# A change to a kernel

A Trainium2 kernel in raw Bass. Each change is traced through the code before it is run; then its result is given, and at the end why.

## The inputs

From the reference program:

~~~python
kernel_name = 'mk_adj_preln_d1_adj_r2_3d62bc'
_drawn_inputs = setup_inputs
def setup_inputs(seed: int=0):
    np.random.seed(seed)
    _w = jnp.asarray
    def _rec_inputs():
        import jax
        import jax.numpy as jnp
        _gk = jax.random.key(seed)
        x = 7.22e-05 + 1 * jax.random.normal(jax.random.fold_in(_gk, 1), (64, 128, 128), jnp.float32)
        _a = jax.random.bernoulli(jax.random.fold_in(_gk, 2), 0.03125, (64, 128, 128))
        _a = jnp.logical_or(_a, jnp.swapaxes(_a, -1, -2))
        _a = jnp.logical_or(_a, jnp.eye(128, dtype=bool))
        _af = _a.astype(jnp.float32)
        adj = _af
        _nm = jnp.ones((64, 128), dtype=bool)
        nodemask = jnp.where(_nm, 1.0, 0.0).astype(jnp.float32)
        return (x, adj, nodemask)
    x, adj, nodemask = _rec_inputs()
    def _L0_gnn_setup():
        import jax, jax.numpy as jnp
        import numpy as np
        B, N, D, C, L = (64, 256, 128, 128, 5)
        EDGE_P = 0.02
        def _gru_cell(m, h, w_ih, w_hh, b_ih, b_hh):
            gi = m @ w_ih.T + b_ih
            gh = h @ w_hh.T + b_hh
            i_r, i_z, i_n = jnp.split(gi, 3, axis=-1)
            h_r, h_z, h_n = jnp.split(gh, 3, axis=-1)
            r = jax.nn.sigmoid(i_r + h_r)
            z = jax.nn.sigmoid(i_z + h_z)
            n = jnp.tanh(i_n + r * h_n)
            return (1.0 - z) * n + z * h
        key = jax.random.key(seed)
        ks = jax.random.split(key, 8)
        x = jax.random.normal(ks[0], (B, N, D), dtype=jnp.float32)
        adj = (jax.random.uniform(ks[1], (B, N, N)) < EDGE_P).astype(jnp.float32)
        mask = jnp.ones((B, N), dtype=jnp.float32)
        s = 1.0 / np.sqrt(C).astype(np.float32)
        weight = jax.random.uniform(ks[2], (L, C, C), minval=-s, maxval=s, dtype=jnp.float32)
        w_ih = jax.random.uniform(ks[3], (3 * C, C), minval=-s, maxval=s, dtype=jnp.float32)
        w_hh = jax.random.uniform(ks[4], (3 * C, C), minval=-s, maxval=s, dtype=jnp.float32)
        b_ih = jax.random.uniform(ks[5], (3 * C,), minval=-s, maxval=s, dtype=jnp.float32)
        b_hh = jax.random.uniform(ks[6], (3 * C,), minval=-s, maxval=s, dtype=jnp.float32)
        return dict(x=x, adj=adj, mask=mask, weight=weight, w_ih=w_ih, w_hh=w_hh, b_ih=b_ih, b_hh=b_hh)
    _L0_gnn_all = _L0_gnn_setup()
    _L0_gnn_in = {k: v for k, v in _L0_gnn_all.items() if k in ('weight', 'w_ih', 'w_hh', 'b_ih', 'b_hh')}
    del _L0_gnn_all
    return {'x': x, 'adj': adj, 'nodemask': nodemask, 'L0_gnn_weight': _L0_gnn_in['weight'], 'L0_gnn_w_ih': _L0_gnn_in['w_ih'], 'L0_gnn_w_hh': _L0_gnn_in['w_hh'], 'L0_gnn_b_ih': _L0_gnn_in['b_ih'], 'L0_gnn_b_hh': _L0_gnn_in['b_hh']}
def setup_inputs(seed=0):
    import zlib
    import numpy as np
    out = dict(_drawn_inputs(seed))
    spreads = {}
    factors = {}
    for name, (base, spread) in spreads.items():
        noise = np.random.default_rng([zlib.crc32(name.encode()), seed]).standard_normal(out[name].shape)
        drawn = base * np.exp(spread * noise) if base else spread * noise
        out[name] = jnp.asarray(drawn.astype(out[name].dtype))
    for name, factor in factors.items():
        out[name] = (out[name] * factor).astype(out[name].dtype)
    return out
~~~

## The kernel

This version passes the check below. Lines that stand in the diff are not repeated here, as marked.

~~~python
from contextlib import ExitStack
import concourse.bass as bass
from concourse import mybir
ALU = mybir.AluOpType
# ... lines 5 to 16 stand in the diff
    B, L = x.shape[0], weight_t.shape[1]
    GROUPS = B // GRAPHS
    WAVES = GROUPS // SLOTS
    ITEMS = L * SLOTS
    V = 2 * GATES * P
    KEPT = (L - 1) * SLOTS
    assert x.shape[1] == P and x.shape[2] == P and GROUPS % SLOTS == 0 and L >= 3 and WAVES >= 2
    x_g = x.rearrange("(g b) n d -> g n b d", b=GRAPHS)
    adj_g = adj.rearrange("(g b) i j -> g i b j", b=GRAPHS)
    out_g = out.rearrange("(g b) n d -> g n b d", b=GRAPHS)
    with ExitStack() as ctx:
        def sb(name, shape, dt=F32):
            return ctx.enter_context(nc.sbuf_tensor(name, shape, dt))
        def bank(name):
            return ctx.enter_context(nc.psum_tensor(name, [P, COLS], F32))
        def sem(name):
            return ctx.enter_context(nc.semaphore(name))
        wt = sb("wt", [P, L, P])
        wih = sb("wih", [P, GATES * P])
        whh = sb("whh", [P, GATES * P])
        whh_hl = sb("whh_hl", [P, V], F32R)
        v_all = sb("v_all", [P, L * V], F32R)
        v_cur = sb("v_cur", [P, V], F32R)
        bih = sb("bih", [P, GATES])
        bhh = sb("bhh", [P, GATES])
# ... lines 42 to 70 stand in the diff
        res_loaded = [sem(f"res_loaded{s}") for s in range(SLOTS)]
        stored = [sem(f"stored{s}") for s in range(SLOTS)]
        zeroed, ident_ready, bias_ready = sem("zeroed"), sem("ident_ready"), sem("bias_ready")
        whh_hi_ready, whh_lo_ready = sem("whh_hi_ready"), sem("whh_lo_ready")
        v_done, v_hi_ready, v_lo_ready = sem("v_done"), sem("v_hi_ready"), sem("v_lo_ready")
        t_done, agg_done = sem("t_done"), sem("agg_done")
        r_done, z_done, hn_done, in_done = sem("r_done"), sem("z_done"), sem("hn_done"), sem("in_done")
        nat_hi_ready, nat_lo_ready = sem("nat_hi_ready"), sem("nat_lo_ready")
        agg_hi_ready, agg_lo_ready = sem("agg_hi_ready"), sem("agg_lo_ready")
        r_ready, z_ready, n_ready = sem("r_ready"), sem("z_ready"), sem("n_ready")
        rhn_ready, pre_n_ready = sem("rhn_ready"), sem("pre_n_ready")
        diff_ready, zdiff_ready, h_ready = sem("diff_ready"), sem("zdiff_ready"), sem("h_ready")
# ... lines 83 to 90 stand in the diff
        def v_part(layer, part):
            return v_all[:, layer * V + part * V // 2:layer * V + (part + 1) * V // 2]
        def graphs(t):
            return t.rearrange("p (b c) -> p b c", b=GRAPHS)
        def item(w, layer, s):
            return w * ITEMS + layer * SLOTS + s
        def kept_before(kind, s):
            return s > 0 if kind == FIRST else kind == MIDDLE or s == 0
        def kept(w, layer, s):
            return w * KEPT + layer * SLOTS + s
        def layers(eng, body):
            def rest(w, after):
                with eng.Fori(1, L - 1) as layer:
                    body(MIDDLE, w, layer, True, True)
                body(LAST, w, L - 1, True, after)
            body(FIRST, 0, 0, False, True)
            with eng.Fori(0, WAVES - 1) as w:
# ... lines 108 to 118 stand in the diff
                return w, s + ahead
            if kind == LAST and after and 0 <= s + ahead - SLOTS < SLOTS:
                return w + 1, s + ahead - SLOTS
            return None
        def takes_x(kind, s, after):
            return (kind == FIRST and s < SLOTS - 1) or (kind == LAST and s == SLOTS - 1 and after)
        block = ctx.enter_context(nc.Block())
        @block.sync
        def _(sp):
            def load(w, s):
                g = w * SLOTS + s
                sp.dma_start(x_in[s][:, :, :], x_g[g]).then_inc(x_loaded[s], DMA)
                sp.dma_start(graphs(adj_in[s][:, :]), adj_g[g]).then_inc(adj_loaded[s], DMA)
            def wave(w, before, after):
                for s in range(SLOTS):
                    g = w * SLOTS + s
                    if before:
                        sp.wait_ge(y_ready, (w - 1) * SLOTS + s + 1)
                    sp.wait_ge(x_loaded[s], (w + 1) * DMA)
# ... lines 138 to 144 stand in the diff
                for s in range(SLOTS):
                    sp.wait_ge(y_ready, w * SLOTS + s + 1)
                    sp.dma_start(out_g[w * SLOTS + s], y[s][:, :, :]).then_inc(stored[s], DMA)
            for s in range(SLOTS):
                load(0, s)
            wave(0, False, True)
            with sp.Fori(1, WAVES - 1) as w:
                wave(w, True, True)
            wave(WAVES - 1, True, False)
            for s in range(SLOTS):
                sp.wait_ge(stored[s], WAVES * DMA)
        @block.tensor
        def _(pe):
            def aggregate(k, s):
                pe.wait_ge(nat_lo_ready, k + 1)
                for b in range(GRAPHS):
                    for part, nat in enumerate((nat_hi[s % 2], nat_lo[s % 2])):
                        last = nc.tensor.matmul(graph(ps_agg, b), graph(nat, b), graph(edges[s], b),
                                                start=(part == 0), stop=(part == 1))
                last.then_inc(agg_done, 1)
            def product(ps, gate, w_hl, hi, lo, start, stop):
                hi_cols, lo_cols = (slice(at, at + P) for at in (gate * P, (GATES + gate) * P))
                nc.tensor.matmul(ps[:, :], w_hl[:, hi_cols], hi[:, :], start=start, stop=False)
                nc.tensor.matmul(ps[:, :], w_hl[:, lo_cols], hi[:, :], start=False, stop=False)
                return nc.tensor.matmul(ps[:, :], w_hl[:, hi_cols], lo[:, :], start=False, stop=stop)
            def output(w, s, k_last):
                pe.wait_ge(h_ready, k_last + 1)
                if not (isinstance(w, int) and w == 0 and s == 0):
                    pe.wait_ge(y_ready, w * SLOTS + s)
                for b in range(GRAPHS):
                    last = nc.tensor.transpose(graph(ps_out, b), graph(hT[s], b), ident[:, :])
                last.then_inc(out_done, 1)
            def body(kind, w, layer, before, after):
                for s in range(SLOTS):
                    k = item(w, layer, s)
                    nxt = (s + 1) % SLOTS
                    has_next = after or s < SLOTS - 1
                    if has_next:
                        if takes_x(kind, s, after):
                            gw, gs = entering(kind, w, s, after, 1)
                            pe.wait_ge(h0_ready, gw * SLOTS + gs + 1)
                        src = h0[nxt % 2] if takes_x(kind, s, after) else hT[nxt]
                        if not takes_x(kind, s, after):
# ... lines 188 to 194 stand in the diff
                    if kind == FIRST:
                        pe.wait_ge(h0T_lo_ready, w * SLOTS + s + 1)
                        if not before and s == 0:
                            pe.wait_ge(whh_lo_ready, 1)
                            pe.wait_ge(v_lo_ready, L)
                    else:
                        pe.wait_ge(h_lo_ready, kept(w, layer - 1, s + 1))
                    if before or s >= 2:
                        pe.wait_ge(r_ready, k - 1)
                    product(ps_r[s % 2], 0, whh_hl, hT_hi[s], hT_lo[s], True, False)
                    if before or s >= 1:
                        pe.wait_ge(z_ready, k)
                    product(ps_z, 1, whh_hl, hT_hi[s], hT_lo[s], True, False)
# ... lines 208 to 216 stand in the diff
                            pe.wait_ge(edges_ready, gw * SLOTS + gs + 1)
                        pe.wait_ge(agg_lo_ready, k + 1)
                        aggregate(k + 1, nxt)
                    else:
                        pe.wait_ge(agg_lo_ready, k + 1)
                    if s == 0:
                        pe.wait_ge(v_cur_ready, w * L + layer + 1)
                    ah, al = agg_hi[s % 2], agg_lo[s % 2]
                    product(ps_r[s % 2], 0, v_cur, ah, al, False, True).then_inc(r_done, 1)
                    product(ps_z, 1, v_cur, ah, al, False, True).then_inc(z_done, 1)
# ... lines 227 to 263 stand in the diff
                if free:
                    act.wait_ge(in_done, k - 1)
                nc.scalar.copy(agg_hi[s % 2][:, :], ps_agg[:, :]).then_inc(agg_hi_ready, 1)
            def tanh(k, s, free):
                act.wait_ge(pre_n_ready, k + 1)
                if free:
                    act.wait_ge(h_ready, k - 1)
                nc.scalar.activation(n_sb[s % 2][:, :], t_sb[s % 2][:, :], ACT.Tanh,
                                     bias=bih[:, 2:3]).then_inc(n_ready, 1)
            def body(kind, w, layer, before, after):
                for s in range(SLOTS):
                    k = item(w, layer, s)
                    nxt, prv = (s + 1) % SLOTS, (s - 1) % SLOTS
# ... lines 277 to 287 stand in the diff
                    if group:
                        relu(*group)
                    if has_next:
                        agg_high(k + 1, nxt, has_prev)
                    act.wait_ge(r_done, k + 1)
                    if before or s >= 2:
                        act.wait_ge(rhn_ready, k - 1)
                    nc.scalar.activation(r_sb[s % 2][:, :], ps_r[s % 2][:, :], ACT.Sigmoid,
                                         bias=bsum[:, 0:1]).then_inc(r_ready, 1)
                    act.wait_ge(z_done, k + 1)
                    if before or s >= 2:
                        act.wait_ge(zdiff_ready, k - 1)
                    nc.scalar.activation(z_sb[s % 2][:, :], ps_z[:, :], ACT.Sigmoid,
                                         bias=bsum[:, 1:2]).then_inc(z_ready, 1)
                    if has_prev and kept_before(kind, s):
                        act.wait_ge(h_ready, k)
                        nc.scalar.copy(hT_hi[prv][:, :], hT[prv][:, :]).then_inc(h_hi_ready, 1)
            act.dma_start(wih[:, :], w_ih_t).then_inc(wih_loaded, DMA)
            act.dma_start(wt[:, :, :], weight_t).then_inc(w_loaded, DMA)
# ... lines 307 to 322 stand in the diff
        def _(dve):
            def edge_matrix(w, s):
                dve.wait_ge(adj_loaded[s], (w + 1) * DMA)
                if not (isinstance(w, int) and w == 0):
                    dve.wait_ge(agg_done, item(w - 1, L - 1, s) + 1)
                nc.vector.tensor_scalar(edges[s][:, :], adj_in[s][:, :], 0.0, None,
                                        ALU.not_equal).then_inc(edges_ready, 1)
            def statistics(w, s):
                g = w * SLOTS + s
                dve.wait_ge(x_loaded[s], (w + 1) * DMA)
                for b in range(GRAPHS):
# ... lines 334 to 370 stand in the diff
                    dve.wait_ge(in_done, k - 1)
                nc.vector.tensor_tensor(agg_lo[s % 2][:, :], ps_agg[:, :], agg_hi[s % 2][:, :].bitcast(F32),
                                        ALU.subtract).then_inc(agg_lo_ready, 1)
            def pre_n(k, s):
                dve.wait_ge(in_done, k + 1)
                dve.wait_ge(rhn_ready, k + 1)
                nc.vector.tensor_tensor(t_sb[s % 2][:, :], ps_in[:, :], t_sb[s % 2][:, :],
                                        ALU.add).then_inc(pre_n_ready, 1)
            def zdiff(k, s):
                dve.wait_ge(diff_ready, k + 1)
                dve.wait_ge(z_ready, k + 1)
                nc.vector.tensor_tensor(d_sb[s % 2][:, :], z_sb[s % 2][:, :], d_sb[s % 2][:, :],
                                        ALU.mult).then_inc(zdiff_ready, 1)
            def output(w, s):
                g = w * SLOTS + s
                dve.wait_ge(out_done, g + 1)
                dve.wait_ge(res_loaded[s], (w + 1) * 2 * DMA)
                if not (isinstance(w, int) and w == 0):
                    dve.wait_ge(stored[s], w * DMA)
                for b in range(GRAPHS):
                    last = nc.vector.scalar_tensor_tensor(out=y[s][:, b, :], in0=graph(ps_out, b),
                                                          scalar=mask_s[s][:, b:b + 1], in1=x_res[s][:, b, :],
                                                          op0=ALU.mult, op1=ALU.add)
                last.then_inc(y_ready, 1)
            def body(kind, w, layer, before, after):
                for s in range(SLOTS):
                    k = item(w, layer, s)
                    nxt, prv = (s + 1) % SLOTS, (s - 1) % SLOTS
                    has_prev, has_next = before or s > 0, after or s < SLOTS - 1
                    if has_prev:
                        pre_n(k - 1, prv)
                    if s == 0:
                        if not before:
# ... lines 404 to 420 stand in the diff
                    if has_prev:
                        zdiff(k - 1, prv)
                    if has_next:
                        agg_low(k + 1, nxt, has_prev)
                    dve.wait_ge(r_ready, k + 1)
                    dve.wait_ge(hn_done, k + 1)
                    if before or s >= 2:
                        dve.wait_ge(n_ready, k - 1)
# ... lines 429 to 493 stand in the diff
    import concourse.bacc as bacc
    from concourse.bass_utils import run_bass_kernel_spmd
    lay = np.ascontiguousarray
    x, adj, nodemask = np.asarray(x), np.asarray(adj), np.asarray(nodemask)
    weight, w_ih, w_hh = np.asarray(L0_gnn_weight), np.asarray(L0_gnn_w_ih), np.asarray(L0_gnn_w_hh)
    b_ih, b_hh = np.asarray(L0_gnn_b_ih), np.asarray(L0_gnn_b_hh)
    arrays = {
        "x": lay(x),
        "adj": lay(adj),
        "mask": lay(nodemask.reshape(-1, GRAPHS, P).transpose(0, 2, 1)),
        "weight_t": lay(weight.transpose(2, 0, 1)),
        "w_ih_t": lay(w_ih.T),
        "w_hh_t": lay(w_hh.T),
        "b_ih": lay(b_ih.reshape(GATES, P).T),
        "b_hh": lay(b_hh.reshape(GATES, P).T),
    }
    nc = bacc.Bacc("TRN2", target_bir_lowering=False, num_devices=1)
    args = [nc.dram_tensor(f"in_{n}", a.shape, mybir.dt.from_np(a.dtype), kind="ExternalInput").ap()
            for n, a in arrays.items()]
    out = nc.dram_tensor("out", x.shape, F32, kind="ExternalOutput").ap()
    gnn_kernel(nc, *args, out)
    r = run_bass_kernel_spmd(nc, [{f"in_{n}": a for n, a in arrays.items()}], core_ids=[0])
    return r.results[0]["out"]
~~~

## The check

Each version is built for the chip and then run in the instruction-level simulator with its race detector on. The run must end, and the outputs must be finite and agree with the reference within bounds. A version can fail by a data race, a semaphore race, a deadlock, NaN or inf, wrong values, a read of memory that it has not written, or a refusal by the build. The simulator fills memory that was never written with NaN and refuses most reads of bytes that still belong to an earlier tile.

## Change 1, to the kernel above

~~~diff
--- before.py
+++ after.py
@@ -5,12 +5,14 @@
 ACT = mybir.ActivationFunctionType
 F32 = mybir.dt.float32
 F32R = mybir.dt.float32r
+F16 = mybir.dt.float16
 P = 128
 GRAPHS = 4
 COLS = GRAPHS * P
 SLOTS = 4
 GATES = 3
 EPS = 1e-5
+NAT_SCALE = 2.0 ** 11
 DMA = 16
 FIRST, MIDDLE, LAST = range(3)
 def gnn_kernel(nc, x, adj, mask, weight_t, w_ih_t, w_hh_t, b_ih, b_hh, out):
@@ -42,29 +44,32 @@
         bsum = sb("bsum", [P, GATES])
         ident = sb("ident", [P, P])
         minus_half = sb("minus_half", [P, GRAPHS])
+        table_in, table_out = sb("table_in", [P, 1]), sb("table_out", [P, 1])
         x_in = [sb(f"x_in{s}", [P, GRAPHS, P]) for s in range(SLOTS)]
         x_res = [sb(f"x_res{s}", [P, GRAPHS, P]) for s in range(SLOTS)]
         mask_s = [sb(f"mask{s}", [P, GRAPHS]) for s in range(SLOTS)]
         adj_in = [sb(f"adj_in{s}", [P, COLS]) for s in range(SLOTS)]
-        edges = [sb(f"edges{s}", [P, COLS], F32R) for s in range(SLOTS)]
+        edges = [sb(f"edges{s}", [P, COLS], F16) for s in range(SLOTS)]
         hT = [sb(f"hT{s}", [P, COLS]) for s in range(SLOTS)]
         hT_hi = [sb(f"hT_hi{s}", [P, COLS], F32R) for s in range(SLOTS)]
         hT_lo = [sb(f"hT_lo{s}", [P, COLS], F32R) for s in range(SLOTS)]
         y = [sb(f"y{s}", [P, GRAPHS, P]) for s in range(SLOTS)]
         def pair(name, dt=F32):
             return [sb(f"{name}{i}", [P, COLS], dt) for i in range(2)]
-        nat_hi, nat_lo = pair("nat_hi", F32R), pair("nat_lo", F32R)
+        nat_hi, nat_lo = pair("nat_hi", F16), pair("nat_lo", F16)
         agg_hi, agg_lo = pair("agg_hi", F32R), pair("agg_lo", F32R)
         r_sb, z_sb, t_sb, n_sb, d_sb = pair("r"), pair("z"), pair("t"), pair("n"), pair("d")
-        normed, h0 = pair("normed"), pair("h0")
+        h0 = pair("h0")
+        centred = [sb(f"centred{s}", [P, GRAPHS, P]) for s in range(SLOTS)]
+        mean = [sb(f"mean{s}", [P, GRAPHS]) for s in range(SLOTS)]
+        rstd = [sb(f"rstd{s}", [P, GRAPHS]) for s in range(SLOTS)]
         stats = sb("stats", [P, GRAPHS, 6])
-        mean, spread, var_sum = (sb(name, [P, GRAPHS]) for name in ("mean", "spread", "var_sum"))
-        var_eps = sb("var_eps", [P, GRAPHS])
-        rstd = sb("rstd", [P, GRAPHS])
+        var_eps = [sb(f"var_eps{s}", [P, GRAPHS]) for s in range(SLOTS)]
+        spread, var_sum = sb("spread", [P, GRAPHS]), sb("var_sum", [P, GRAPHS])
         ps_t, ps_agg, ps_out = bank("ps_t"), bank("ps_agg"), bank("ps_out")
         ps_r = [bank("ps_r0"), bank("ps_r1")]
         ps_z, ps_hn, ps_in = bank("ps_z"), bank("ps_hn"), bank("ps_in")
-        ps_v = [ps_r[0], ps_r[1], ps_z, ps_hn, ps_in]
+        ps_v = [ps_in, ps_hn, ps_z, ps_r[1], ps_out]
         w_loaded, wih_loaded, whh_loaded, b_loaded = sem("w_loaded"), sem("wih_loaded"), sem("whh_loaded"), sem("b_loaded")
         x_loaded = [sem(f"x_loaded{s}") for s in range(SLOTS)]
         adj_loaded = [sem(f"adj_loaded{s}") for s in range(SLOTS)]
@@ -83,8 +88,8 @@
         h_hi_ready, h_lo_ready = sem("h_hi_ready"), sem("h_lo_ready")
         v_cur_ready = sem("v_cur_ready")
         stats_ready, mean_ready, var_ready, rstd_ready = sem("stats_ready"), sem("mean_ready"), sem("var_ready"), sem("rstd_ready")
-        normed_ready, h0_ready, edges_ready = sem("normed_ready"), sem("h0_ready"), sem("edges_ready")
-        h0T_ready, h0T_hi_ready, h0T_lo_ready = sem("h0T_ready"), sem("h0T_hi_ready"), sem("h0T_lo_ready")
+        centred_ready, h0_ready, edges_ready = sem("centred_ready"), sem("h0_ready"), sem("edges_ready")
+        h0T_hi_ready, h0T_lo_ready = sem("h0T_hi_ready"), sem("h0T_lo_ready")
         out_done, y_ready = sem("out_done"), sem("y_ready")
         def graph(t, b):
             return t[:, b * P:(b + 1) * P]
@@ -108,11 +113,11 @@
                 rest(w, True)
                 body(FIRST, w + 1, 0, True, True)
             rest(WAVES - 1, False)
-        def finished(kind, w, s):
-            if kind == LAST and s >= 2:
-                return w, s - 2
-            if kind == FIRST and s < 2 and not (isinstance(w, int) and w == 0):
-                return w - 1, s + 2
+        def finished(kind, w, s, ago):
+            if kind == LAST and s >= ago:
+                return w, s - ago
+            if kind == FIRST and s < ago and not (isinstance(w, int) and w == 0):
+                return w - 1, s + SLOTS - ago
             return None
         def entering(kind, w, s, after, ahead):
             if kind == FIRST and s + ahead < SLOTS:
@@ -138,7 +143,7 @@
                     sp.dma_start(x_res[s][:, :, :], x_in[s][:, :, :]).then_inc(res_loaded[s], DMA)
                     sp.dma_start(mask_s[s][:, :], mask[g]).then_inc(res_loaded[s], DMA)
                     if after:
-                        sp.wait_ge(normed_ready, w * SLOTS + s + 1)
+                        sp.wait_ge(centred_ready, w * SLOTS + s + 1)
                         sp.wait_ge(edges_ready, w * SLOTS + s + 1)
                         sp.wait_ge(res_loaded[s], (w + 1) * 2 * DMA)
                         load(w + 1, s)
@@ -188,7 +193,7 @@
                             pe.wait_ge(h_ready, k - SLOTS + 2)
                         pe.wait_ge(nat_lo_ready, k + 1)
                         if kind == FIRST:
-                            pe.wait_ge(h0T_lo_ready, w * SLOTS + s + 1)
+                            pe.wait_ge(h0T_hi_ready, w * SLOTS + s + 1)
                         for b in range(GRAPHS):
                             last = nc.tensor.transpose(graph(ps_t, b), graph(src, b), ident[:, :])
                         last.then_inc(t_done, 1)
@@ -208,9 +213,6 @@
                     if before or s >= 1:
                         pe.wait_ge(rhn_ready, k)
                     product(ps_hn, 2, whh_hl, hT_hi[s], hT_lo[s], True, True).then_inc(hn_done, 1)
-                    group = finished(kind, w, s)
-                    if group:
-                        output(*group, k - 2)
                     if has_next:
                         if takes_x(kind, s, after):
                             gw, gs = entering(kind, w, s, after, 1)
@@ -227,37 +229,48 @@
                     if before or s >= 1:
                         pe.wait_ge(pre_n_ready, k)
                     product(ps_in, 2, v_cur, ah, al, True, True).then_inc(in_done, 1)
+                    group = finished(kind, w, s, 2)
+                    if group:
+                        output(*group, k - 2)
+            def v_product(layer):
+                nc.tensor.matmul(ps_v[layer][:, 0:GATES * P], wt[:, layer, :], wih[:, :],
+                                 start=True, stop=True).then_inc(v_done, 1)
             pe.wait_ge(w_loaded, DMA)
             pe.wait_ge(wih_loaded, DMA)
-            for layer in range(L):
-                nc.tensor.matmul(ps_v[layer][:, 0:GATES * P], wt[:, layer, :], wih[:, :],
-                                 start=True, stop=True).then_inc(v_done, 1)
+            v_product(0)
             pe.wait_ge(ident_ready, 1)
             pe.wait_ge(h0_ready, 1)
             for b in range(GRAPHS):
                 last = nc.tensor.transpose(graph(ps_t, b), graph(h0[0], b), ident[:, :])
             last.then_inc(t_done, 1)
+            for layer in range(1, L - 1):
+                v_product(layer)
             pe.wait_ge(edges_ready, 1)
             aggregate(0, 0)
+            v_product(L - 1)
             layers(pe, body)
             for s in (SLOTS - 2, SLOTS - 1):
                 output(WAVES - 1, s, item(WAVES - 1, L - 1, s))
         @block.scalar
         def _(act):
             def relu(w, s):
-                act.wait_ge(normed_ready, w * SLOTS + s + 1)
+                g = w * SLOTS + s
+                act.wait_ge(rstd_ready, g + 1)
+                act.wait_ge(centred_ready, g + 1)
                 if not (isinstance(w, int) and w == 0 and s < 2):
-                    act.wait_ge(h0T_lo_ready, w * SLOTS + s - 1)
-                nc.scalar.activation(h0[s % 2][:, :], normed[s % 2][:, :], ACT.Relu).then_inc(h0_ready, 1)
-            def split_h0(w, k, s, free):
-                act.wait_ge(h0_ready, w * SLOTS + s + 1)
-                if free:
-                    act.wait_ge(agg_done, k - 1)
-                nc.scalar.copy(nat_hi[s % 2][:, :], h0[s % 2][:, :]).then_inc(nat_hi_ready, 1)
+                    act.wait_ge(h0T_hi_ready, g - 1)
+                    act.wait_ge(nat_lo_ready, item(w, 0, s) - 1 if s >= 2 else item(w - 1, 0, s + 2) + 1)
+                for b in range(GRAPHS):
+                    last = nc.scalar.activation(graph(h0[s % 2], b), centred[s][:, b, :], ACT.Relu,
+                                                scale=rstd[s][:, b:b + 1])
+                last.then_inc(h0_ready, 1)
+            def nat_high(k, s, src):
+                nc.scalar.mul(nat_hi[s % 2][:, :], src[:, :], NAT_SCALE).then_inc(nat_hi_ready, 1)
+            def take_h0(w, k, s):
                 act.wait_ge(t_done, k + 1)
                 if not (isinstance(w, int) and w == 0):
                     act.wait_ge(out_done, (w - 1) * SLOTS + s + 1)
-                nc.scalar.copy(hT[s][:, :], ps_t[:, :]).then_inc(h0T_ready, 1)
+                nc.scalar.copy(hT[s][:, :], ps_t[:, :])
                 nc.scalar.copy(hT_hi[s][:, :], ps_t[:, :]).then_inc(h0T_hi_ready, 1)
             def agg_high(k, s, free):
                 act.wait_ge(agg_done, k + 1)
@@ -277,11 +290,14 @@
                     has_prev, has_next = before or s > 0, after or s < SLOTS - 1
                     if has_next and takes_x(kind, s, after):
                         gw, gs = entering(kind, w, s, after, 1)
-                        split_h0(gw, k + 1, gs, has_prev)
+                        act.wait_ge(h0_ready, gw * SLOTS + gs + 1)
+                        act.wait_ge(agg_done, k)
+                        nat_high(k + 1, gs, h0[gs % 2])
+                        take_h0(gw, k + 1, gs)
                     elif has_next:
                         act.wait_ge(t_done, k + 2)
                         act.wait_ge(agg_done, k)
-                        nc.scalar.copy(nat_hi[nxt % 2][:, :], ps_t[:, :]).then_inc(nat_hi_ready, 1)
+                        nat_high(k + 1, nxt, ps_t)
                     if has_prev:
                         tanh(k - 1, prv, before or s >= 3)
                     group = entering(kind, w, s, after, 2)
@@ -307,16 +323,24 @@
             act.dma_start(whh[:, :], w_hh_t).then_inc(whh_loaded, DMA)
             act.dma_start(bih[:, :], b_ih).then_inc(b_loaded, DMA)
             act.dma_start(bhh[:, :], b_hh).then_inc(b_loaded, DMA)
+            act.wait_ge(zeroed, 1)
+            nc.scalar.activation(table_out[:, :], table_in[:, :], ACT.Sigmoid)
+            def v_high(layer):
+                act.wait_ge(v_done, layer + 1)
+                nc.scalar.mul(v_part(layer, 0), ps_v[layer][:, 0:GATES * P], 1 / NAT_SCALE).then_inc(v_hi_ready, 1)
+            relu(0, 0)
+            act.wait_ge(h0_ready, 1)
+            nat_high(0, 0, h0[0])
             act.wait_ge(whh_loaded, DMA)
             nc.scalar.copy(whh_hl[:, 0:V // 2], whh[:, :]).then_inc(whh_hi_ready, 1)
-            for layer in range(L):
-                act.wait_ge(v_done, layer + 1)
-                nc.scalar.copy(v_part(layer, 0), ps_v[layer][:, 0:GATES * P]).then_inc(v_hi_ready, 1)
+            v_high(0)
+            take_h0(0, 0, 0)
+            for layer in range(1, L - 1):
+                v_high(layer)
+            agg_high(0, 0, False)
+            v_high(L - 1)
+            relu(0, 1)
             act.wait_ge(bias_ready, 1)
-            relu(0, 0)
-            relu(0, 1)
-            split_h0(0, 0, 0, False)
-            agg_high(0, 0, False)
             layers(act, body)
             tanh(WAVES * ITEMS - 1, SLOTS - 1, True)
         @block.vector
@@ -334,37 +358,23 @@
                     last = nc.vector.bn_stats(stats[:, b, :], x_in[s][:, b, :])
                 last.then_inc(stats_ready, 1)
                 dve.wait_ge(stats_ready, g + 1)
-                nc.vector.tensor_tensor(mean[:, :], stats[:, :, 1], stats[:, :, 4], ALU.add)
+                nc.vector.tensor_tensor(mean[s][:, :], stats[:, :, 1], stats[:, :, 4], ALU.add)
                 nc.vector.tensor_tensor(spread[:, :], stats[:, :, 1], stats[:, :, 4], ALU.subtract)
                 nc.vector.tensor_tensor(var_sum[:, :], stats[:, :, 2], stats[:, :, 5], ALU.add).then_inc(mean_ready, 1)
                 dve.wait_ge(mean_ready, 3 * g + 1)
-                nc.vector.tensor_scalar(mean[:, :], mean[:, :], 0.5, None, ALU.mult)
+                nc.vector.tensor_scalar(mean[s][:, :], mean[s][:, :], 0.5, None, ALU.mult)
                 nc.vector.scalar_tensor_tensor(out=spread[:, :], in0=spread[:, :], scalar=P / 4, in1=spread[:, :],
                                                op0=ALU.mult, op1=ALU.mult).then_inc(mean_ready, 1)
                 dve.wait_ge(mean_ready, 3 * g + 2)
                 nc.vector.tensor_tensor(var_sum[:, :], var_sum[:, :], spread[:, :], ALU.add).then_inc(mean_ready, 1)
                 dve.wait_ge(mean_ready, 3 * g + 3)
-                nc.vector.tensor_scalar(var_eps[:, :], var_sum[:, :], 1.0 / P, EPS, ALU.mult,
+                nc.vector.tensor_scalar(var_eps[s][:, :], var_sum[:, :], 1.0 / P, EPS, ALU.mult,
                                         ALU.add).then_inc(var_ready, 1)
-            def normalise(w, s):
-                g = w * SLOTS + s
-                dve.wait_ge(rstd_ready, g + 1)
-                if not (isinstance(w, int) and w == 0 and s < 2):
-                    dve.wait_ge(h0_ready, g - 1)
-                for b in range(GRAPHS):
-                    last = nc.vector.tensor_scalar(graph(normed[s % 2], b), x_in[s][:, b, :],
-                                                   mean[:, b:b + 1], rstd[:, b:b + 1],
-                                                   ALU.subtract, ALU.mult)
-                last.then_inc(normed_ready, 1)
-            def split_h0(w, k, s, free):
+            def nat_low(k, s, src):
                 dve.wait_ge(nat_hi_ready, k + 1)
-                if free:
-                    dve.wait_ge(agg_done, k - 1)
-                nc.vector.tensor_tensor(nat_lo[s % 2][:, :], h0[s % 2][:, :], nat_hi[s % 2][:, :].bitcast(F32),
-                                        ALU.subtract).then_inc(nat_lo_ready, 1)
-                dve.wait_ge(h0T_hi_ready, w * SLOTS + s + 1)
-                nc.vector.tensor_tensor(hT_lo[s][:, :], ps_t[:, :], hT_hi[s][:, :].bitcast(F32),
-                                        ALU.subtract).then_inc(h0T_lo_ready, 1)
+                nc.vector.scalar_tensor_tensor(out=nat_lo[s % 2][:, :], in0=src[:, :], scalar=NAT_SCALE,
+                                               in1=nat_hi[s % 2][:, :], op0=ALU.mult,
+                                               op1=ALU.subtract).then_inc(nat_lo_ready, 1)
             def agg_low(k, s, free):
                 dve.wait_ge(agg_hi_ready, k + 1)
                 if free:
@@ -404,17 +414,13 @@
                             dve.wait_ge(v_lo_ready, L)
                         nc.vector.tensor_copy(v_cur[:, :], v_all[:, bass.ds(layer * V, V)]).then_inc(v_cur_ready, 1)
                     if has_next and takes_x(kind, s, after):
-                        gw, gs = entering(kind, w, s, after, 1)
-                        split_h0(gw, k + 1, gs, has_prev)
+                        nat_low(k + 1, nxt, h0[nxt % 2])
                     elif has_next:
-                        dve.wait_ge(nat_hi_ready, k + 2)
-                        dve.wait_ge(agg_done, k)
-                        nc.vector.tensor_tensor(nat_lo[nxt % 2][:, :], ps_t[:, :], nat_hi[nxt % 2][:, :].bitcast(F32),
-                                                ALU.subtract).then_inc(nat_lo_ready, 1)
-                    group = finished(kind, w, s)
+                        nat_low(k + 1, nxt, ps_t)
+                    group = finished(kind, w, s, 3)
                     if group:
                         output(*group)
-                    for ahead, job in ((2, edge_matrix), (3, normalise), (4, statistics)):
+                    for ahead, job in ((2, edge_matrix), (4, statistics)):
                         group = entering(kind, w, s, after, ahead)
                         if group:
                             job(*group)
@@ -429,65 +435,86 @@
                     nc.vector.scalar_tensor_tensor(out=t_sb[s % 2][:, :], in0=ps_hn[:, :], scalar=bhh[:, 2:3],
                                                    in1=r_sb[s % 2][:, :], op0=ALU.add,
                                                    op1=ALU.mult).then_inc(rhn_ready, 1)
+            def v_low(layer):
+                dve.wait_ge(v_hi_ready, layer + 1)
+                nc.vector.scalar_tensor_tensor(out=v_part(layer, 1), in0=ps_v[layer][:, 0:GATES * P],
+                                               scalar=1 / NAT_SCALE, in1=v_part(layer, 0).bitcast(F32),
+                                               op0=ALU.mult, op1=ALU.subtract).then_inc(v_lo_ready, 1)
             statistics(0, 0)
-            normalise(0, 0)
             edge_matrix(0, 0)
-            dve.wait_ge(b_loaded, 2 * DMA)
-            nc.vector.tensor_tensor(bsum[:, :], bih[:, :], bhh[:, :], ALU.add).then_inc(bias_ready, 1)
+            statistics(0, 1)
+            nat_low(0, 0, h0[0])
             dve.wait_ge(whh_hi_ready, 1)
             nc.vector.tensor_tensor(whh_hl[:, V // 2:V], whh[:, :], whh_hl[:, 0:V // 2].bitcast(F32),
                                     ALU.subtract).then_inc(whh_lo_ready, 1)
-            for layer in range(L):
-                dve.wait_ge(v_hi_ready, layer + 1)
-                nc.vector.tensor_tensor(v_part(layer, 1), ps_v[layer][:, 0:GATES * P],
-                                        v_part(layer, 0).bitcast(F32), ALU.subtract).then_inc(v_lo_ready, 1)
-            statistics(0, 1)
-            normalise(0, 1)
+            for layer in range(L - 1):
+                v_low(layer)
+            agg_low(0, 0, False)
+            v_low(L - 1)
+            dve.wait_ge(b_loaded, 2 * DMA)
+            nc.vector.tensor_tensor(bsum[:, :], bih[:, :], bhh[:, :], ALU.add).then_inc(bias_ready, 1)
             edge_matrix(0, 1)
-            split_h0(0, 0, 0, False)
             statistics(0, 2)
-            normalise(0, 2)
-            agg_low(0, 0, False)
             statistics(0, 3)
             layers(dve, body)
             pre_n(WAVES * ITEMS - 1, SLOTS - 1)
+            output(WAVES - 1, SLOTS - 3)
             output(WAVES - 1, SLOTS - 2)
             zdiff(WAVES * ITEMS - 1, SLOTS - 1)
             output(WAVES - 1, SLOTS - 1)
         @block.gpsimd
         def _(pool):
-            def reciprocal_root(g):
+            def centre(w, s):
+                g = w * SLOTS + s
                 pool.wait_ge(var_ready, g + 1)
-                nc.gpsimd.tensor_tensor(rstd[:, :], var_eps[:, :], minus_half[:, :], ALU.pow).then_inc(rstd_ready, 1)
-            def update(k, s):
+                nc.gpsimd.tensor_tensor(rstd[s][:, :], var_eps[s][:, :], minus_half[:, :], ALU.pow).then_inc(rstd_ready, 1)
+                nc.gpsimd.tensor_tensor(centred[s][:, :, :], x_in[s][:, :, :],
+                                        mean[s][:, :].unsqueeze(2).to_broadcast([P, GRAPHS, P]),
+                                        ALU.subtract).then_inc(centred_ready, 1)
+            def difference(k, s):
                 pool.wait_ge(n_ready, k + 1)
                 nc.gpsimd.tensor_tensor(d_sb[s % 2][:, :], hT[s][:, :], n_sb[s % 2][:, :],
                                         ALU.subtract).then_inc(diff_ready, 1)
+            def update(k, s):
                 pool.wait_ge(zdiff_ready, k + 1)
                 nc.gpsimd.tensor_tensor(hT[s][:, :], n_sb[s % 2][:, :], d_sb[s % 2][:, :],
                                         ALU.add).then_inc(h_ready, 1)
+            def low(s):
+                return nc.gpsimd.tensor_tensor(hT_lo[s][:, :], hT[s][:, :], hT_hi[s][:, :].bitcast(F32), ALU.subtract)
+            def take_h0(w, s):
+                pool.wait_ge(h0T_hi_ready, w * SLOTS + s + 1)
+                low(s).then_inc(h0T_lo_ready, 1)
             def body(kind, w, layer, before, after):
                 for s in range(SLOTS):
                     k = item(w, layer, s)
                     prv = (s - 1) % SLOTS
-                    if before or s > 0:
+                    has_prev = before or s > 0
+                    if has_prev:
+                        difference(k - 1, prv)
+                    if takes_x(kind, s, after):
+                        take_h0(*entering(kind, w, s, after, 1))
+                    if has_prev:
                         update(k - 1, prv)
                     group = entering(kind, w, s, after, 4)
                     if group:
-                        reciprocal_root(group[0] * SLOTS + group[1])
-                    if (before or s > 0) and kept_before(kind, s):
+                        centre(*group)
+                    if has_prev and kept_before(kind, s):
                         pool.wait_ge(h_hi_ready, kept(w, layer, s))
-                        nc.gpsimd.tensor_tensor(hT_lo[prv][:, :], hT[prv][:, :], hT_hi[prv][:, :].bitcast(F32),
-                                                ALU.subtract).then_inc(h_lo_ready, 1)
+                        low(prv).then_inc(h_lo_ready, 1)
+            nc.gpsimd.memset(table_in[:, :], 0.0).then_inc(zeroed, 1)
             nc.gpsimd.memset(ident[:, :], 0.0).then_inc(zeroed, 1)
-            pool.wait_ge(zeroed, 1)
+            pool.wait_ge(zeroed, 2)
             nc.gpsimd.affine_select(out=ident[:, :], in_=ident[:, :], compare_op=ALU.not_equal, fill=1.0, base=0,
                                     pattern=[[-1, P]], channel_multiplier=1).then_inc(ident_ready, 1)
             nc.gpsimd.memset(minus_half[:, :], -0.5).then_inc(zeroed, 1)
-            pool.wait_ge(zeroed, 2)
-            for g in range(SLOTS):
-                reciprocal_root(g)
+            pool.wait_ge(zeroed, 3)
+            centre(0, 0)
+            centre(0, 1)
+            take_h0(0, 0)
+            centre(0, 2)
+            centre(0, 3)
             layers(pool, body)
+            difference(WAVES * ITEMS - 1, SLOTS - 1)
             update(WAVES * ITEMS - 1, SLOTS - 1)
 def kernel(x, adj, nodemask, L0_gnn_weight, L0_gnn_w_ih, L0_gnn_w_hh, L0_gnn_b_ih, L0_gnn_b_hh):
     import numpy as np
~~~

### Trace

**Step 1. Hunks in order.**
- Constants: F16 and NAT_SCALE = 2048.
- Buffers: `edges`, `nat_hi`, `nat_lo` become F16. `normed` goes. `centred[s]`, `mean[s]`, `rstd[s]`, `var_eps[s]` exist per slot, and `table_in`, `table_out` are added. `ps_v` becomes ps_in, ps_hn, ps_z, ps_r[1], ps_out.
- Semaphores: `normed_ready` becomes `centred_ready`; `h0T_ready` goes.
- `finished` takes `ago`.
- SP waits on `centred_ready`.
- PE: ps_t reuse waits on `h0T_hi_ready`; `output` moves to the end of the body; the v products are spread out.
- ACT: `relu` scales by rstd, `nat_high` scales by 2048, the prologue is reordered and a Sigmoid warm-up is added.
- DVE: `normalise` goes, `nat_low` is added, `output` runs three items late, `v_low` is scaled.
- Pool: centring, the h0 low part, and `difference` split from `update`.

**Step 2. Space and scale.** `centred` adds 8 KiB per partition and `normed` frees 4. F16 frees 4 in `edges` and 4 in the nat pairs, so the total falls. A normalised row of 128 is at most about 11.3, and the GRU mixes h with a tanh, so |h| never grows. 11.3 × 2048 is about 23,100, inside F16. Hi and lo give roughly 22 bits. Every source of `nat`, h0 or ps_t, takes the factor; `v_high` and `v_low` both take 1/2048, so `agg` times `v_cur` comes out unscaled. The `whh` products use unscaled hT. The factor is a power of two, so the v split stays exact.

**Step 3. Is relu(centred · rstd) the old value?** rstd = pow(var_eps, -0.5) is positive. ACT computes func(scale·in + bias), and `scale=rstd[s][:, b:b+1]` is a [P,1] operand, as the Trainium skill's ScalarE page permits. The value is the same.

**Step 4. Operand legality.** The aggregate matmul has F16 on both sides and an FP32 bank. `nat_low` and `v_low` have at most one PSUM input, as the PSUM page requires. Pool's `centre`, `low` and `difference` touch SBUF only, which matters because GpSimd cannot reach PSUM. Each F32R result that PE consumes is written through an F32R output. The broadcast of `mean` steps zero in the free dimension only.

**Step 5. Prologue, by hand.**
Pool: memset table_in (zeroed 1), ident (2), `wait_ge(zeroed, 2)`, affine_select, minus_half (3), centre(0,0).
ACT: zeroed ≥ 1 covers `table_in`, the first memset; then relu(0,0), h0_ready 1, nat_high(0).
DVE: statistics(0,0), edges, statistics(0,1), nat_low(0) behind nat_hi_ready 1.
PE: v 0 into ps_in, transpose into ps_t after h0_ready 1, v 1 to 3, aggregate(0,0) after nat_lo_ready 1, v 4 into ps_out.
ACT then takes v 0, h0 (t_done 1), v 1 to 3, agg_high (agg_done 1), v 4, relu(0,1), bias_ready. DVE matches: v 0 to 3, agg_low, v 4, bsum. Pool's take_h0(0,0) needs h0T_hi_ready 1, which ACT gives without needing centre(0,2). No cycle appears. `bsum` moves after the v work, but ACT reads it only after `bias_ready`.

**Step 6. Can PE overwrite a ps_v bank early?** The first product into ps_r[0], ps_z or the rest comes after `pe.wait_ge(v_lo_ready, L)`. Each `v_low` waits on `v_hi_ready`, so ACT and DVE also read each bank in turn. ps_out sees its first output long after that.

**Step 7. ps_t.** For x items only ACT reads ps_t: hT, then hT_hi with `h0T_hi_ready`. DVE and Pool use h0 and hT instead. At FIRST s=0 PE's next transpose waits nat_lo_ready 1 and h0T_hi_ready 1. At FIRST s=3 the latter is 4w+4. In MIDDLE and LAST, nat_lo_ready k+1 follows ACT's read, then DVE's. The weakened wait still covers every reader.

**Step 8. nat buffers without DVE's `agg_done` wait.** Writing item k+1 needs item k-1 aggregated, that is agg_done ≥ k. ACT waits that before `nat_high`, and DVE waits `nat_hi_ready` k+2, so nat_lo inherits the order.

**Step 9. h0[s%2].** `relu` for g must follow the PE, ACT and DVE reads of g-2. h0T_hi_ready g-1 covers the transpose; nat_lo_ready covers DVE, and `nat_high` with it, since `nat_low` waits nat_hi_ready. For w=0, s=2 the value is item(0,0,2)-1 = 1, item 0 done. For s=0 of wave w it is item(w-1,0,2)+1, which is the right item.

**Step 10. centred, rstd, mean without direct waits.** Can centre(w+1,s) overwrite `centred[s]` before relu(w,s) reads it? Pool in LAST has passed `difference(k-1)` behind n_ready k; that tanh follows every relu of wave w on ACT. Can statistics(w+1,s) overwrite `mean[s]` or `var_eps[s]` under centre(w,s)? It waits x_loaded (w+2)·16, and SP loads only after `centred_ready` w·4+s+1. That chain also protects `x_in`.

**Step 11. hT, hT_hi, hT_lo on entry.** `take_h0` on ACT waits out_done (w-1)·4+s+1 before writing hT[s]. PE's output comes after its LAST products, so the old hi and lo reads are over. Pool writes hT_lo after h0T_hi_ready, hence after the same out_done. PE reads hi and lo after `h0T_lo_ready`.

**Step 12. Does the later output deadlock?** At LAST s=2 PE ends with output(w,0); ACT needs out_done 4w+1 at LAST s=3. DVE at LAST s=3 does output(w,0), giving y_ready 4w+1, which PE's output(w,1) awaits at the end of s=3. At FIRST s=0, DVE does output(w,1), PE output(w,2); ACT's take_h0(w+1,2) at FIRST s=1 needs the latter. At FIRST s=1 PE does output(w,3), DVE drains it at s=2. Those PE ends need pre_n_ready k, DVE's first work in that body, and h_ready k-1, from Pool's previous body. No wait points forward.
The tail: DVE does output 1, output 2, zdiff, output 3. PE does 2 (y_ready from 1), then 3, which needs Pool's last update after zdiff. It ends, and each output runs once.

**Step 13. Pool's split.** difference(k) writes d_sb[k%2] after update(k-2), which waited on zdiff. In body k-1, Pool's take_h0 sits between difference and update; ACT gives h0T_hi_ready before the tanh that difference needs, so both arrive. n_sb reuse remains behind `h_ready`.

**Step 14. Weighing.** The printed lines show no fault. The riskiest new access is Pool's write to `centred[s]` with only `var_ready` in front; it is closed by `pool.wait_ge(n_ready, k + 1)` in `difference`, run earlier in the same body. Left over is a small chance of a builder objection to the F16 or broadcast operands. The forecast is that this version passes.

Verdict before the run: it passes the check (chance of passing: 88 in 100).

### Result

The version passed the check.

## Why change 1 passed

A near version failed with a data race:

~~~text
RaceCondition: Single-core race (core 0)
WRITE(var_eps) without proper synchronization with prior op READ(var_eps) which is Pool instruction #10, but this WRITE is only synchronized with Pool instructions through #4.
Prior Instruction I-2811 :  PL TensorTensor wait:S[var_ready]>=1 out=[dt.float32@rstd0_set:[[4, 128], [1, 4]]] in=[dt.float32@var_eps_set:[[4, 128], [1, 4]], dt.float32@minus_half_set:[[4, 128], [1, 4]]] op=AluOpType.pow  update:S[rstd_ready]++1
[cut]
~~~

From that version to this one:

~~~diff
--- before.py
+++ after.py
@@ -65,5 +65,6 @@
         rstd = [sb(f"rstd{s}", [P, GRAPHS]) for s in range(SLOTS)]
         stats = sb("stats", [P, GRAPHS, 6])
-        spread, var_sum, var_eps = (sb(name, [P, GRAPHS]) for name in ("spread", "var_sum", "var_eps"))
+        var_eps = [sb(f"var_eps{s}", [P, GRAPHS]) for s in range(SLOTS)]
+        spread, var_sum = sb("spread", [P, GRAPHS]), sb("var_sum", [P, GRAPHS])
         ps_t, ps_agg, ps_out = bank("ps_t"), bank("ps_agg"), bank("ps_out")
         ps_r = [bank("ps_r0"), bank("ps_r1")]
@@ -368,5 +369,5 @@
                 nc.vector.tensor_tensor(var_sum[:, :], var_sum[:, :], spread[:, :], ALU.add).then_inc(mean_ready, 1)
                 dve.wait_ge(mean_ready, 3 * g + 3)
-                nc.vector.tensor_scalar(var_eps[:, :], var_sum[:, :], 1.0 / P, EPS, ALU.mult,
+                nc.vector.tensor_scalar(var_eps[s][:, :], var_sum[:, :], 1.0 / P, EPS, ALU.mult,
                                         ALU.add).then_inc(var_ready, 1)
             def nat_low(k, s, src):
@@ -467,5 +468,5 @@
                 g = w * SLOTS + s
                 pool.wait_ge(var_ready, g + 1)
-                nc.gpsimd.tensor_tensor(rstd[s][:, :], var_eps[:, :], minus_half[:, :], ALU.pow).then_inc(rstd_ready, 1)
+                nc.gpsimd.tensor_tensor(rstd[s][:, :], var_eps[s][:, :], minus_half[:, :], ALU.pow).then_inc(rstd_ready, 1)
                 nc.gpsimd.tensor_tensor(centred[s][:, :, :], x_in[s][:, :, :],
                                         mean[s][:, :].unsqueeze(2).to_broadcast([P, GRAPHS, P]),
~~~

The easiest place to break is `var_eps`. The old DVE sequence ran `normalise(0, 0)`, with `dve.wait_ge(rstd_ready, g + 1)`, before `statistics(0, 1)`, so Pool's `pow` had read `var_eps` before DVE wrote it again. The change deletes `normalise` and that wait, and the prologue puts `statistics(0, 1)` soon after `statistics(0, 0)`.

The near version kept one `var_eps`. Its message names the Pool read, the `rstd0` `pow` behind `var_ready` >= 1, as unordered with a later write. The writer is cut off; it is likely the `tensor_scalar` of `statistics(0, 1)`.

Here `var_eps[s]` gives every slot its own bytes. The next write to the same bytes is `statistics(w+1, s)`, behind `dve.wait_ge(x_loaded[s], (w + 1) * DMA)` with w+1 for w. SP issues that load only after `centred_ready` reaches w * SLOTS + s + 1. `centre` raises it on the subtract that follows the `pow`. Each Q7 core ends its share of one instruction before the next (GPSIMD page), and completion needs all eight cores, so the `pow` has read.

The rule, from the message: a write must be ordered after every earlier read of its bytes.

On a chip. No chip run of this version is shown, and a pass in the simulator leaves that open.

The trace in hindsight. The forecast was right. Step 10 decided it: it asks whether `statistics(w+1,s)` can overwrite `var_eps[s]` under `centre(w,s)` and closes it by `x_loaded` (w+2)·16 and `centred_ready` w·4+s+1; both recount. It does not name the removed `rstd_ready` wait, nor the neighbouring-slot case in the prologue, which only the per-slot buffers of step 1 cover. One clause is too strong: step 2's "|h| never grows" holds only as a bound, since a mix of h with a tanh stays within max(|h|, 1) and an element below 1 may grow; the F16 range argument stands. Step 14 ranked `centred[s]` riskiest; the near run broke at `var_eps`. The pass settles the doubt left there about a builder objection to F16 or broadcast operands.

To carry over. When a change removes a consumer block from one engine's queue, list the waits that go with it and check each buffer they also guarded against reuse; here per-slot copies with a longer reuse chain replace the removed `rstd_ready` wait.
